# A change to a kernel

A Trainium2 kernel in raw Bass for eight cores. Each change is traced through the code before it is run; then its result is given, and at the end why.

## The inputs

From the reference program:

~~~python
kernel_name = 'mk_adaln_d1_jaxref_r8_c58ec4'
~~~

The reference program's inputs, by name, type and shape, before any split over the cores:

~~~text
L0_attn_x: float32 [8, 512, 128]
L0_attn_wq: float32 [1024, 128]
L0_attn_wk: float32 [1024, 128]
L0_attn_wv: float32 [1024, 128]
L0_attn_wo: float32 [128, 1024]
L0_ffn_g_shared: float32 [128]
L0_ffn_W1_s: float32 [2, 128, 512]
L0_ffn_b1_s: float32 [2, 512]
L0_ffn_W2_s: float32 [2, 512, 128]
L0_ffn_b2_s: float32 [2, 128]
L0_ffn_g_routed: float32 [128]
L0_ffn_W1_r: float32 [8, 128, 512]
L0_ffn_b1_r: float32 [8, 512]
L0_ffn_W2_r: float32 [8, 512, 128]
L0_ffn_b2_r: float32 [8, 128]
L0_ffn_centroids: float32 [128, 8]
L0_c: float32 [8, 128]
L0_wmod: float32 [128, 768]
~~~

## The kernel

This version passes the check below. Parts that the changes do not touch are left out, as marked.

~~~python
from contextlib import ExitStack
import concourse.bass as bass
from concourse import mybir
F32 = mybir.dt.float32
F32R = mybir.dt.float32r
ACT = mybir.ActivationFunctionType
ALU = mybir.AluOpType
AX = mybir.AxisListType
CORES = 8
P = 128
SEQ, C = 512, 128
CHUNKS, DH = 16, 64
PAIRS = CHUNKS // 2
GT = SEQ // CHUNKS
NPOS = GT * CHUNKS
GROUPS = SEQ // GT
QUADS, GQ = SEQ // P, P // GT
IT = NPOS // P
KQ = GQ * IT
TILES = QUADS * KQ
E_S, E_R, HID = 2, 8, 512
E = E_S + E_R
HT = HID // P
TOPK = 2
EPS_LN = 1e-5
EPS_RMS = float(2.0 ** -23)
EULER = 2.718281828459045
RING_S, RING_T, RING_P = 3, 2, 6
RING_H, RING_G, RING_Y, RING_W = 2, 4, 3, 2
EARLY = 6
T_LAG = 5
QK_AT, V_AT, Y_AT = (0, 4, 8, 12), (3, 7, 11, 15), (12, 13, 14, 15)
PV_AT = (12, 13, 13, 14, 16, 16, 17, 17)
O_AT = 18
TAIL, LAST_TAIL = 32, 77
LAST = 97
HALF_SEQ = SEQ // 2
E_HALVED = E_S + 1
UNITS = ([(e, h, t, HALF_SEQ) for t in (0, HALF_SEQ) for e in range(E_HALVED) for h in range(HT)]
         + [(e, h, 0, SEQ) for e in range(E_HALVED, E) for h in range(HT)])
NU, NA = len(UNITS), E_HALVED * HT
MOD_AT, MOD_STEP, SPLIT_AT, WARM = 3, 2, 14, 20
A_AT = (67, 74, 75) + tuple(range(77, 97))
ROUTE_STEP = 13
W2_LAG, SEL, Y_LAG, END = 4, -3, 5, 9
GATES_AT = NA + 9
SUMS = 1 + E_R
LOW = 32
def end_of(s):
    return NA + (E_S + s) * HT - 1
def sum_of(e):
    return max(0, e - E_S + 1)
def chain(eng, sem):
    seen = [0]
    def link(ins):
        seen[0] += 1
        ins.then_inc(sem, 1)
        eng.wait_ge(sem, seen[0])
    return link
def program(nc, dram):
    with ExitStack() as ctx:
        sem = lambda name: ctx.enter_context(nc.semaphore(name))
        sb = lambda name, shape, dt=F32: ctx.enter_context(nc.sbuf_tensor("t_" + name, shape, dt))
        psum = lambda name: ctx.enter_context(nc.psum_tensor(name, [P, 512], F32))
        ident, lower = sb("ident", [P, P]), sb("lower", [P, E_R, E_R])
        x, hT = sb("x", [P, QUADS, C]), sb("hT", [P, QUADS, P])
        mod = sb("mod", [P, 4, C])
        modT = sb("modT", [P, 3])
        unH, unL = sb("unH", [P, SEQ], F32R), sb("unL", [P, SEQ], F32R)
        wq, wk, wv, wo = (sb(name, [P, CHUNKS * DH]) for name in ("wq", "wk", "wv", "wo"))
# ... lines 71 to 76 left out
        wmod = raw[:].rearrange("p r k n -> p (r k n)")[:, 0:6 * C]
        stats, mv, rstd = sb("stats", [P, 6]), sb("mv", [P, QUADS, 2]), sb("rstd", [P, QUADS])
        sign, signT = sb("sign", [P, 2, C]), sb("signT", [P, 1])
        Q, KH, KL = (sb(name, [P, 2, GQ, NPOS], F32R) for name in ("Q", "KH", "KL"))
        V = sb("V", [P, 2, GQ, IT, DH])
        prob = sb("prob", [P, RING_P, NPOS])
        PT = sb("PT", [P, GQ, IT, NPOS])
        O = sb("O", [P, PAIRS, P])
# ... lines 85 to 87 left out
        euler, minus_half = sb("euler", [P, E_R]), sb("minus_half", [P, 1])
# ... lines 89 to 92 left out
        GH, GL = KH[:, 0], KL[:, 0]
        part, acc = PT[:, 1, 0:3, :], PT[:, 1, 3, :]
        w_late = {"w1H": Q[:, 0], "w1L": Q[:, 1], "w2H": KH[:, 1], "w2L": KL[:, 1]}
        def weights(name, e):
            return w_early[name][:, e, :] if e < EARLY else w_late[name][:, e - EARLY, :]
        bank_s = [psum("bank_s%d" % i) for i in range(RING_S)]
        bank_t = [psum("bank_t%d" % i) for i in range(RING_T)]
        bank_o, bank_qkv, bank_yu = psum("bank_o"), psum("bank_qkv"), psum("bank_yu")
        VW = IT * DH
        ps_y, ps_u = bank_yu[:, 0:C], bank_yu[:, C:2 * C]
        first_qk = (bank_qkv, bank_s[0], bank_s[1], bank_s[2])
        first_v = (bank_yu, bank_t[1], bank_t[0], bank_o)
        ps_mod, ps_modT, ps_z = bank_yu, bank_t[1][:, VW:VW + 3], (bank_o, bank_t[0], bank_t[0], bank_t[0])
        bank_h, bank_y = (bank_s[0], bank_s[1]), (bank_t[0], bank_t[1], bank_o)
        bank_g, bank_x, bank_back = (bank_qkv, bank_s[2]), bank_yu, (bank_yu, bank_s[0])
        c_loaded, small_loaded = sem("c_loaded"), sem("small_loaded")
        wmod_loaded = [sem("wmod_loaded%d" % i) for i in range(2)]
        x_loaded = [sem("x_loaded%d" % q) for q in range(QUADS)]
        wk_loaded = [sem("wk_loaded%d" % i) for i in range(2)]
        wq_loaded, wv_loaded, wo_loaded = sem("wq_loaded"), sem("wv_loaded"), sem("wo_loaded")
        expert_loaded = [sem("expert_loaded%d" % i) for i in range(RING_W)]
        const_ready, exp_c, silu_ready, modT_done, modT_ready, mod_done, mod_out, wq_ready, wo_ready = map(sem, (
            "const_ready", "exp_c", "silu_ready", "modT_done", "modT_ready", "mod_done", "mod_out", "wq_ready",
            "wo_ready"))
        mv_ready, rstd_ready, z_ready, zT_done, h_ready = map(sem, (
            "mv_ready", "rstd_ready", "z_ready", "zT_done", "h_ready"))
        qk_done, part_hi, part_lo, k_copied, v_done, v_ready = map(sem, (
            "qk_done", "part_hi", "part_lo", "k_copied", "v_done", "v_ready"))
        s_done, max_done, exp_done, rden_done, p_scaled, t_done, t_out, pv_done, o_dve, o_act, y_done = map(sem, (
            "s_done", "max_done", "exp_done", "rden_done", "p_scaled", "t_done", "t_out", "pv_done", "o_dve", "o_act",
            "y_done"))
        x_new, mv2_ready, rstd2_ready, u_ready, ms_ready, rr_ready, un_ready, x_out = map(sem, (
            "x_new", "mv2_ready", "rstd2_ready", "u_ready", "ms_ready", "rr_ready", "un_ready", "x_out"))
        unT_done, un_hi, un_lo, logit_done, logit_out, score_exp, cent_ready = map(sem, (
# ... lines 127 to 133 left out
        HALF = (slice(0, DH), slice(DH, P))
        def wait(eng, s, count):
            if count > 0:
                eng.wait_ge(s, count)
        def by_group(rows, bank):
            return bank[rows, :].rearrange("p (c g t) -> p c g t", c=4, g=GQ)
        def into_groups(buf, rows, par, half, odd):
            v = buf[rows, par, :, :].rearrange("p g (c o t) -> p o c g t", o=2, t=GT)
            return v[:, odd, 4 * half:4 * half + 4]
        def o_half(m, p, odd):
            slot = (2 * p + m) % GQ
            return (O[HALF[odd], :, slot * GT:(slot + 1) * GT],
                    bank_o[HALF[m], :].rearrange("p (c o t) -> p o c t", o=2, t=GT)[:, odd])
        def qk_bank(quad, f):
            return first_qk[f] if quad == 0 else bank_qkv
        def v_bank(quad, slot):
            return (first_v[slot] if quad == 0 else bank_qkv)[:, 0:VW]
        def tail_quad(k, offset):
            if k == LAST_TAIL + offset:
                return QUADS - 1
            q, r = divmod(k - TAIL - offset, KQ)
            return q if r == 0 and 0 <= q < QUADS - 1 else None
        def units_at(k):
            return [A_AT.index(k)] if k in A_AT else []
        def g_buffer(u):
            return prob[:, (TILES + u % RING_G) % RING_P, 0:UNITS[u][3]]
        LATE_UNITS = range(len(A_AT), NU + END)
        def pe_qk(pe, quad, f):
            w, half = (wk, wq)[f // 2], f % 2
            if quad == 0:
                pe.wait_ge(*((wk_loaded[f], 16) if f < 2 else (wq_ready, 1)))
            else:
                pe.wait_ge(v_ready, GQ * quad + f)
            pe.wait_ge(h_ready, quad + 1)
            for c in range(4):
                pair = 4 * half + c
                mm = pe.matmul(qk_bank(quad, f)[:, c * P:(c + 1) * P], w[:, pair * P:(pair + 1) * P], hT[:, quad, :],
                               start=True, stop=True)
            mm.then_inc(qk_done, 1)
        def pe_v(pe, quad, slot):
            if quad == 0 and slot == 0:
                pe.wait_ge(wv_loaded, 16)
            if quad == 0 and slot == 2:
                pe.wait_ge(h_ready, QUADS)
            if quad:
                pe.wait_ge(part_lo, 2 * (4 * quad + slot) + 2)
            rows = wv[:].rearrange("p (a c d) -> p c a d", c=4, d=DH)
            for c in range(4):
                mm = pe.matmul(v_bank(quad, slot)[c * GT:(c + 1) * GT, :], hT[:, quad, slot * GT:(slot + 1) * GT],
                               rows[:, c], start=True, stop=True, tile_position=(0, c * GT))
            mm.then_inc(v_done, 1)
        def pe_slot(pe, k):
            if k < TILES:
                quad, kq = divmod(k, KQ)
                par, slot, i = quad % 2, kq // IT, k % IT
                if kq == 0:
                    pe.wait_ge(part_lo, 8 * (quad + 1))
                    pe.wait_ge(k_copied, 64 * (quad + 1))
                wait(pe, exp_done, k - RING_S + 1)
                for part in (KH, KL):
                    mm = pe.matmul(bank_s[k % RING_S][:], Q[:, par, slot, i * P:(i + 1) * P], part[:, par, slot, :],
                                   start=(part is KH), stop=(part is KL))
                mm.then_inc(s_done, 1)
                if quad + 1 < QUADS and kq in V_AT:
                    pe_v(pe, quad + 1, V_AT.index(kq))
            kt = k - T_LAG
            if 0 <= kt < TILES:
                pe.wait_ge(p_scaled, kt + 1)
                wait(pe, t_out, kt - RING_T + 1)
                for a in range(IT):
                    mm = pe.transpose(bank_t[kt % RING_T][:, a * P:(a + 1) * P],
                                      prob[:, kt % RING_P, a * P:(a + 1) * P], ident[:])
                mm.then_inc(t_done, 1)
            for j, at in enumerate(PV_AT):
                p, r = divmod(k - at, 8)
                if r == 0 and 0 <= p < GROUPS // 2:
                    pe_pv(pe, p, j)
            quad, kq = divmod(k, KQ)
            if quad + 1 < QUADS and kq in QK_AT:
                pe_qk(pe, quad + 1, QK_AT.index(kq))
            quad, kq = k // KQ - 1, k % KQ
            if kq in Y_AT and 0 <= quad < QUADS:
                if kq == Y_AT[0]:
                    pe.wait_ge(o_dve, 4 * (quad + 1))
                    pe.wait_ge(o_act, 4 * (quad + 1))
                    wait(pe, logit_out, quad)
                    pe.wait_ge(wo_ready, 2)
                done = 2 * Y_AT.index(kq)
                for c in range(done, done + 2) if quad < QUADS - 1 else range(PAIRS) if done == 0 else ():
                    mm = pe.matmul(ps_y, O[:, c, :], wo[:, c * C:(c + 1) * C], start=(c == 0), stop=(c == PAIRS - 1),
                                   skip_group_check=True)
                if kq == Y_AT[-1 if quad < QUADS - 1 else 0]:
                    mm.then_inc(y_done, 1)
            quad = tail_quad(k, 6)
            if quad is not None:
                pe.wait_ge(un_ready, quad + 1)
                wait(pe, logit_out, quad)
                pe.transpose(ps_u, unq[:], ident[:]).then_inc(unT_done, 1)
            quad = tail_quad(k, 9)
            if quad is not None:
                if quad == 0:
                    pe.wait_ge(cent_ready, 1)
                pe.wait_ge(un_lo, quad + 1)
                cols = slice(quad * P, (quad + 1) * P)
                for n, (un, ce) in enumerate(((unH, centH), (unL, centH), (unH, centL))):
                    mm = pe.matmul(ps_u[:, 0:E_R], un[:, cols], ce[:], start=(n == 0), stop=(n == 2),
                                   skip_group_check=True)
                mm.then_inc(logit_done, 1)
            for u in units_at(k):
                pe_unit(pe, u)
# ... lines 244 to 258 left out
        def pe_unit(pe, u):
            if u < NU:
# ... lines 261 to 273 left out
                if u == GATES_AT:
                    pe.wait_ge(gate_ready, QUADS)
                    for q in range(QUADS):
                        mm = pe.transpose(bank_x[0:E_R, q * P:(q + 1) * P], gate[:, q, :], ident[:])
                    mm.then_inc(gT_done, 1)
            for s in range(1, SUMS):
                if u == end_of(s) - SEL:
# ... lines 281 to 283 left out
                    wait(pe, gate_out, s - 2)
                    pe.matmul(bank_g[s % 2][:], sel[:, s - 1, :], gT[:], start=True, stop=True).then_inc(gate_done, 1)
            v = u - W2_LAG
            if 0 <= v < NU:
# ... lines 288 to 301 left out
                for n_pass, (w, g) in enumerate((("w2H", GH), ("w2H", GL), ("w2L", GH))):
                    mm = pe.matmul(bank_y[s % RING_Y][:, t0:t0 + n], weights(w, e)[:, h * P:(h + 1) * P],
                                   g[:, v % RING_G, 0:n], start=bool(first and n_pass == 0),
                                   stop=bool(closes and n_pass == 2), skip_group_check=True)
                mm.then_inc(w2_done, 1)
        def back_at(q):
            return bank_back[q // 2][:, q % 2 * P:(q % 2 + 1) * P]
        def pe_back(pe):
# ... lines 310 to 317 left out
            for q in range(QUADS):
                mm = pe.matmul(back_at(q), last[:, q * P:(q + 1) * P], ident[:], start=False, stop=True,
                               is_transpose=True, skip_group_check=True)
                if q % 2:
                    mm.then_inc(back_done, 1)
        def act_qk(act, quad, f):
            for odd in range(2):
                act.wait_ge(qk_done, 4 * quad + f + 1)
                act.activation(into_groups((KH, Q)[f // 2], HALF[0], quad % 2, f % 2, odd),
                               by_group(HALF[odd], qk_bank(quad, f)), ACT.Copy).then_inc(part_hi, 1)
        def act_slot(act, k):
            if k < TILES:
                act.wait_ge(max_done, k + 1)
                wait(act, t_done, k - RING_P + 1)
                r = k % RING_P
                act.activation(prob[:, r, :], bank_s[k % RING_S][:], ACT.Exp, bias=nmax[:, r:r + 1],
                               accum_out=den[:, r:r + 1]).then_inc(exp_done, 1)
                quad, kq = divmod(k, KQ)
                if quad + 1 < QUADS and kq in QK_AT:
                    act_qk(act, quad + 1, QK_AT.index(kq))
            kt = k - T_LAG
            if 0 <= kt < TILES:
                g, i = divmod(kt, IT)
                act.wait_ge(t_done, kt + 1)
                if i == 0:
                    wait(act, pv_done, g // 2 - 1)
                act.activation(PT[:, g % GQ, :, i * P:(i + 1) * P],
                               bank_t[kt % RING_T][:].rearrange("p (a q) -> p a q", a=IT), ACT.Copy).then_inc(t_out, 1)
            p, r = divmod(k - O_AT, 8)
            if r == 0 and 0 <= p < GROUPS // 2:
                act.wait_ge(pv_done, p + 1)
                wait(act, y_done, p // 2)
                for odd in range(2):
                    o, sums = o_half(1, p, odd)
                    act.activation(o, sums, ACT.Copy).then_inc(o_act, 1)
            quad = tail_quad(k, 3)
            if quad is not None:
                act.wait_ge(u_ready, quad + 1)
                act.activation(sq[:], uq[:], ACT.Square, accum_out=ms[:]).then_inc(ms_ready, 1)
            quad = tail_quad(k, 7)
            if quad is not None:
                act.wait_ge(unT_done, quad + 1)
                act.activation(unH[:, quad * P:(quad + 1) * P], ps_u, ACT.Copy).then_inc(un_hi, 1)
            if k == TILES + 1:
                act.preload_act_table_set("gelu_and_others")
            for u in units_at(k):
                act_unit(act, u)
        def act_unit(act, u):
# ... lines 366 to 375 left out
            if 0 <= v < NU:
# ... lines 377 to 380 left out
                act.wait_ge(g_ready, v + 1)
                act.activation(GH[:, v % RING_G, 0:n], g_buffer(v), ACT.Copy).then_inc(g_hi, 1)
            if u == GATES_AT + 1:
                act.wait_ge(gT_done, 1)
                act.wait_ge(gT_zero, 1)
                act.activation(gT[0:E_R, :], bank_x[0:E_R, :], ACT.Copy).then_inc(gT_hi, 1)
        def dve_qk(dve, quad, f, odd):
            dve.wait_ge(part_hi, 2 * (4 * quad + f) + odd + 1)
            hi, lo = ((KH, KL), (Q, Q))[f // 2]
            dve.tensor_tensor(into_groups(lo, HALF[f // 2], quad % 2, f % 2, odd), by_group(HALF[odd], qk_bank(quad, f)),
                              into_groups(hi, HALF[0], quad % 2, f % 2, odd), ALU.subtract).then_inc(part_lo, 1)
        def dve_v(dve, quad, slot):
            dve.wait_ge(v_done, GQ * quad + slot + 1)
            wait(dve, pv_done, 2 * (quad - 2) + slot // 2 + 1)
            dve.tensor_copy(V[:, quad % 2, slot, :, :], v_bank(quad, slot).rearrange("p (a d) -> p a d", d=DH)
                            ).then_inc(v_ready, 1)
        def dve_slot(dve, link, k):
            if k < TILES:
                r = k % RING_P
                dve.wait_ge(s_done, k + 1)
                dve.tensor_reduce(nmax[:, r:r + 1], bank_s[k % RING_S][:], AX.X, ALU.max, negate=True
                                  ).then_inc(max_done, 1)
            if 1 <= k <= TILES:
                r = (k - 1) % RING_P
                dve.wait_ge(exp_done, k)
                dve.reciprocal(rden[:, r:r + 1], den[:, r:r + 1]).then_inc(rden_done, 1)
            quad, kq = divmod(k - 1, KQ)
            if 1 <= quad + 1 < QUADS and kq in QK_AT:
                for odd in range(2):
                    dve_qk(dve, quad + 1, QK_AT.index(kq), odd)
            quad, kq = divmod(k, KQ)
            if quad + 1 < QUADS and kq in V_AT:
                dve_v(dve, quad + 1, V_AT.index(kq))
            p, r = divmod(k - O_AT, 8)
            if r == 0 and 0 <= p < GROUPS // 2:
                dve.wait_ge(pv_done, p + 1)
                wait(dve, y_done, p // 2)
                for odd in range(2):
                    o, sums = o_half(0, p, odd)
                    dve.tensor_copy(o, sums).then_inc(o_dve, 1)
            dve_tail(dve, link, k)
            for u in units_at(k):
                dve_unit(dve, u)
        def dve_mod(dve, link, step):
# ... lines 425 to 440 left out
            if step in (6, 7):
                if step == 6:
                    dve.wait_ge(wo_loaded, 16)
                w = wo[:].rearrange("p (a c) -> p a c", c=C)[:, (step - 6) * PAIRS // 2:(step - 5) * PAIRS // 2]
                dve.tensor_tensor(w, w, mod[:, 0, :].unsqueeze(1).to_broadcast([P, PAIRS // 2, C]), ALU.mult
                                  ).then_inc(wo_ready, 1)
        def dve_tail(dve, link, k):
            quad = tail_quad(k, 0)
            if quad is not None:
                dve.wait_ge(y_done, quad + 1)
                wait(dve, x_out, quad)
                dve.tensor_tensor(xq[:], ps_y, x[:, quad, :], ALU.add).then_inc(x_new, 1)
                dve.wait_ge(x_new, quad + 1)
                link(dve.bn_stats(stats[:], xq[:]))
                dve.bn_aggr(mv2[:], stats[:]).then_inc(mv2_ready, 1)
            quad = tail_quad(k, 2)
            if quad is not None:
                dve.wait_ge(rstd2_ready, quad + 1)
                link(dve.tensor_scalar(uq[:], xq[:], mv2[:, 0:1], rstd2[:], ALU.subtract, ALU.mult))
                link(dve.tensor_tensor(uq[:], uq[:], mod[:, 2, :], ALU.mult))
                dve.tensor_tensor(uq[:], uq[:], mod[:, 1, :], ALU.add).then_inc(u_ready, 1)
            quad = tail_quad(k, 5)
            if quad is not None:
# ... lines 464 to 527 left out
        def split_step(pool, i):
# ... lines 529 to 542 left out
            if step == 4:
                pool.tensor_tensor(weights("w2L", e), w2, weights("w2H", e), ALU.subtract).then_inc(w_split, 1)
        pool_links = []
        def split_link(ins):
            pool_links[0](ins)
        def pool_slot(pool, k):
# ... lines 549 to 555 left out
            if quad is not None:
                pool.wait_ge(mv2_ready, quad + 1)
                pool_links[0](pool.tensor_scalar(rstd2[:], mv2[:, 1:2], EPS_LN, 1.0, ALU.add, ALU.mult))
                pool.tensor_tensor(rstd2[:], rstd2[:], minus_half[:], ALU.pow).then_inc(rstd2_ready, 1)
            quad = tail_quad(k, 4)
            if quad is not None:
                pool.wait_ge(ms_ready, quad + 1)
                pool_links[0](pool.tensor_scalar(rr[:], ms[:], C * EPS_RMS, 1.0, ALU.add, ALU.mult))
                pool.tensor_tensor(rr[:], rr[:], minus_half[:], ALU.pow).then_inc(rr_ready, 1)
                pool_links[0](pool.tensor_tensor(gu[:], uq[:], mod[:, 3, :], ALU.mult))
                pool.tensor_tensor(x[:, quad, :], xq[:], gu[:], ALU.add).then_inc(x_out, 1)
            quad = tail_quad(k, 11)
            if quad is not None:
                pool.wait_ge(logit_out, quad + 1)
                pool.tensor_tensor(score[:, quad, :], euler[:], neg_logit[:, quad, :], ALU.pow).then_inc(score_exp, 1)
            if k in SPLIT_SLOTS:
                split_step(pool, SPLIT_SLOTS.index(k))
        SPLIT_SLOTS = list(range(LAST))[SPLIT_AT::2][:5 * EARLY]
        def load_expert(eng, e):
            w1, w2, i = ("w1s", "w2s", e) if e < E_S else ("w1r", "w2r", e - E_S)
            done = expert_loaded[e % RING_W]
            eng.dma_start(raw[:, e % RING_W, 0, :], dram[w1][i]).then_inc(done, 16)
            eng.dma_start(raw[:, e % RING_W, 1, :].rearrange("p (h c) -> p h c", h=HT),
                          dram[w2][i].rearrange("(h p) c -> p h c", p=P)).then_inc(done, 16)
        def copy_keys(sp, quad):
            for half in range(2):
                for buf, ready in ((KH, part_hi), (KL, part_lo)):
                    sp.wait_ge(ready, 2 * (4 * quad + half) + 2)
                    cols = slice(8 * half * GT, 8 * (half + 1) * GT)
                    sp.dma_start(buf[HALF[1], quad % 2, :, cols].bitcast(F32),
                                 buf[HALF[0], quad % 2, :, cols].bitcast(F32)).then_inc(k_copied, 16)
        block = ctx.enter_context(nc.Block())
        @block.sync
        def _(sp):
            xr = dram["x"].rearrange("(q p) c -> p q c", p=P)
            sp.dma_start(x[:, 0, :], xr[:, 0, :]).then_inc(x_loaded[0], 16)
            sp.dma_start(wmod[:, 0:2 * C], dram["wmod"][:, 0:2 * C]).then_inc(wmod_loaded[0], 16)
            for i in range(2):
                cols = slice(i * 4 * P, (i + 1) * 4 * P)
                sp.dma_start(wk[:, cols], dram["wkT"][:, cols]).then_inc(wk_loaded[i], 16)
            sp.dma_start(wq[:], dram["wqT"]).then_inc(wq_loaded, 16)
            sp.dma_start(wv[:], dram["wvT"]).then_inc(wv_loaded, 16)
            sp.dma_start(wmod[:, 2 * C:], dram["wmod"][:, 2 * C:]).then_inc(wmod_loaded[1], 16)
            for name, t in (("cent", cent), ("g2", g2), ("b1", b1), ("b2T", b2T)):
                sp.dma_start(t[:], dram[name]).then_inc(small_loaded, 16)
            sp.dma_start(wo[:], dram["woT"]).then_inc(wo_loaded, 16)
            copy_keys(sp, 0)
            sp.wait_ge(mod_done, 2)
            for e in range(RING_W):
                load_expert(sp, e)
            nxt = RING_W
            for quad in range(1, QUADS):
                copy_keys(sp, quad)
                if quad == QUADS - 2:
                    sp.wait_ge(w_split, 2 * (nxt - RING_W + 1))
                    load_expert(sp, nxt)
                    nxt += 1
            for e in range(nxt, E):
                sp.wait_ge(w_split, 2 * (e - RING_W + 1))
                load_expert(sp, e)
            out = dram["out"].rearrange("(q p) c -> p q c", p=P)
            for i in range(2):
                half = slice(i * QUADS // 2, (i + 1) * QUADS // 2)
                sp.wait_ge(res_ready, i + 1)
                sp.dma_start(out[:, half, :], x[:, half, :]).then_inc(stored, 16)
            sp.wait_ge(stored, 32)
        @block.tensor
        def _(pe):
            pe.wait_ge(const_ready, 1)
            for i in range(WARM):
                pe.transpose(bank_s[0][:, 0:P], ident[:], ident[:])
            pe.wait_ge(wmod_loaded[0], 16)
            pe.wait_ge(z_ready, 1)
            pe.transpose(ps_z[0][:, 0:P], hT[:, 0, :], ident[:]).then_inc(zT_done, 1)
            pe.wait_ge(silu_ready, 1)
            for k in range(2):
                mm = pe.matmul(ps_modT[:, k:k + 1], wmod[:, k * C:(k + 1) * C], sc[:], start=True, stop=True)
            mm.then_inc(modT_done, 1)
            for f in range(4):
                pe_qk(pe, 0, f)
                if f == 1:
                    for q in range(1, QUADS):
                        pe.wait_ge(z_ready, q + 1)
                        mm = pe.transpose(ps_z[q][:, q * P:(q + 1) * P], hT[:, q, :], ident[:])
                    mm.then_inc(zT_done, 1)
            for slot in range(GQ):
                pe_v(pe, 0, slot)
            for k in range(LAST):
                pe_slot(pe, k)
                if k == MOD_AT:
                    pe.wait_ge(wmod_loaded[1], 16)
                    pe.wait_ge(silu_ready, 2)
                    pe.wait_ge(v_ready, 1)
                    pe.matmul(ps_mod[:], scB[:], wmod[:, 2 * C:6 * C], start=True, stop=True).then_inc(mod_done, 1)
                if k == MOD_AT + MOD_STEP:
                    pe.wait_ge(mod_out, 1)
                    pe.matmul(ps_mod[:, 0:1], wmod[:, 5 * C:6 * C], sc[:], start=True, stop=True).then_inc(mod_done, 1)
            for u in LATE_UNITS:
                pe_unit(pe, u)
            pe_back(pe)
        @block.scalar
        def _(act):
            act.preload_act_table_set("exp_and_others")
            act.dma_start(cT[:], dram["cT"]).then_inc(c_loaded, 16)
            xr = dram["x"].rearrange("(q p) c -> p q c", p=P)
            for q in range(1, QUADS):
                act.dma_start(x[:, q, :], xr[:, q, :]).then_inc(x_loaded[q], 16)
            act.wait_ge(c_loaded, 16)
            act.activation(ec[:], cT[:], ACT.Exp, scale=-1.0).then_inc(exp_c, 1)
            act.wait_ge(modT_ready, 1)
            for q in range(QUADS):
                act.wait_ge(zT_done, min(q, 1) + 1)
                act.activation(hT[:, q, :], ps_z[q][:, q * P:(q + 1) * P], ACT.Identity, scale=modT[:, 1:2],
                               bias=modT[:, 0:1]).then_inc(h_ready, 1)
                if q == 0:
                    for f in range(2):
                        act_qk(act, 0, f)
            for f in range(2, 4):
                act_qk(act, 0, f)
            for k in range(LAST):
                act_slot(act, k)
                if k == MOD_AT:
                    act.wait_ge(mod_done, 1)
                    act.activation(mod[:].rearrange("p k c -> p (k c)"), ps_mod[:], ACT.Copy).then_inc(mod_out, 1)
                if k == MOD_AT + MOD_STEP:
                    act.wait_ge(mod_done, 2)
                    act.activation(modT[:, 2:3], ps_mod[:, 0:1], ACT.Copy).then_inc(mod_out, 1)
            for u in LATE_UNITS:
                act_unit(act, u)
        @block.vector
        def _(dve):
            link = chain(dve, dve_chain)
            def statistics(q):
                dve.wait_ge(x_loaded[q], 16)
                wait(dve, mv_ready, q)
                link(dve.bn_stats(stats[:], x[:, q, :]))
                dve.bn_aggr(mv[:, q, :], stats[:]).then_inc(mv_ready, 1)
            def normalized(q):
                dve.wait_ge(mv_ready, q + 1)
                dve.wait_ge(rstd_ready, q + 1)
                dve.tensor_scalar(hT[:, q, :], x[:, q, :], mv[:, q, 0:1], rstd[:, q:q + 1], ALU.subtract, ALU.mult
                                  ).then_inc(z_ready, 1)
            statistics(0)
            dve.wait_ge(exp_c, 1)
            link(dve.tensor_scalar(ec[:], ec[:], 1.0, None, ALU.add))
            link(dve.reciprocal(ec[:], ec[:]))
            dve.tensor_tensor(sc[:], ec[:], cT[:], ALU.mult).then_inc(silu_ready, 1)
            normalized(0)
            dve.wait_ge(modT_done, 1)
            dve.tensor_copy(modT[:, 0:1], ps_modT[:, 0:1])
            dve.tensor_scalar(modT[:, 1:2], ps_modT[:, 1:2], 1.0, None, ALU.add).then_inc(modT_ready, 1)
            for q in range(1, QUADS):
                statistics(q)
            dve.wait_ge(silu_ready, 1)
            dve.tensor_copy(scB[:], sc[:].to_broadcast([P, P])).then_inc(silu_ready, 1)
            for q in range(1, QUADS):
                normalized(q)
            for f in range(4):
                for odd in range(2):
                    dve_qk(dve, 0, f, odd)
            for slot in range(GQ):
                dve_v(dve, 0, slot)
            for k in range(LAST):
                dve_slot(dve, link, k)
                if 0 <= k - MOD_AT - MOD_STEP - 1 < 8:
                    dve_mod(dve, link, k - MOD_AT - MOD_STEP - 1)
                if k == MOD_AT + 12:
                    dve.wait_ge(small_loaded, 64)
                    link(dve.tensor_copy(centH[:], cent[:]))
                    dve.tensor_tensor(centL[:], cent[:], centH[:], ALU.subtract).then_inc(cent_ready, 1)
                    dve.tensor_tensor(b2s[:], b2T[:, 0:1], b2T[:, 1:2], ALU.add)
                    dve.wait_ge(const_ready, 1)
                    dve.tensor_scalar(gT[:].rearrange("p (q c) -> p q c", q=QUADS),
                                      ident[:].unsqueeze(1).to_broadcast([P, QUADS, P]), 0.0, None, ALU.mult
                                      ).then_inc(gT_zero, 1)
                    dve.tensor_tensor(sel[:], ident[:, 0:E_R].unsqueeze(2).to_broadcast([P, E_R, P]),
                                      ident[:, LOW:LOW + E_R].unsqueeze(2).to_broadcast([P, E_R, P]), ALU.add
                                      ).then_inc(sel_ready, 1)
            for u in LATE_UNITS:
                dve_unit(dve, u)
            for i in range(2):
                half = slice(i * QUADS // 2, (i + 1) * QUADS // 2)
                dve.wait_ge(back_done, i + 1)
                dve.tensor_tensor(x[:, half, :], bank_back[i][:, 0:HALF_SEQ].rearrange(
                    "p (q c) -> p q c", c=C), x[:, half, :], ALU.add).then_inc(res_ready, 1)
        @block.gpsimd
        def _(pool):
            link = chain(pool, pool_chain)
            pool_links.append(link)
            link(pool.memset(ident[:], 0.0))
            pool.affine_select(out=ident[:], in_=ident[:], compare_op=ALU.not_equal, fill=1.0, base=0,
                               pattern=[[-1, P]], channel_multiplier=1).then_inc(const_ready, 1)
            link(pool.memset(minus_half[:], -0.5))
            for q in range(QUADS):
                pool.wait_ge(mv_ready, q + 1)
                link(pool.tensor_scalar(rstd[:, q:q + 1], mv[:, q, 1:2], EPS_LN, 1.0, ALU.add, ALU.mult))
                pool.tensor_tensor(rstd[:, q:q + 1], rstd[:, q:q + 1], minus_half[:], ALU.pow).then_inc(rstd_ready, 1)
            pool.wait_ge(wq_loaded, 16)
            pool.tensor_scalar(wq[:], wq[:], float(DH) ** -0.5, 1.0, ALU.mult, ALU.mult).then_inc(wq_ready, 1)
            link(pool.memset(lower[:], 1.0))
            pool.affine_select(out=lower[:], in_=lower[:], compare_op=ALU.is_gt, fill=0.0, base=0,
                               pattern=[[1, E_R], [-1, E_R]], channel_multiplier=0)
            pool.memset(euler[:], EULER)
            for k in range(LAST):
                pool_slot(pool, k)
            for i in range(5 * EARLY, 5 * E):
                split_step(pool, i)
            for s in range(1, SUMS - 1):
                pool.wait_ge(y_gated, s + 1)
                wait(pool, acc_done, s - 1)
                first = part[:, 0, :] if s == 1 else acc
                pool.tensor_tensor(acc, first, part[:, s % 3, :], ALU.add).then_inc(acc_done, 1)
def kernel(L0_attn_x, L0_attn_wq, L0_attn_wk, L0_attn_wv, L0_attn_wo, L0_ffn_g_shared, L0_ffn_W1_s, L0_ffn_b1_s,
           L0_ffn_W2_s, L0_ffn_b2_s, L0_ffn_g_routed, L0_ffn_W1_r, L0_ffn_b1_r, L0_ffn_W2_r, L0_ffn_b2_r,
# ... lines 770 to 788 left out
    dram = {k[:-5]: nc.dram_tensor(k, v.shape, F32, kind="ExternalInput").ap() for k, v in maps[0].items()}
    dram["out"] = nc.dram_tensor("out_dram", (SEQ, C), F32, kind="ExternalOutput").ap()
# ... lines 791 to 794 left out
~~~

## The check

Each version is built for the chip and then run in the instruction-level simulator with its race detector on. The run must end, and the outputs must be finite and agree with the reference within bounds. A version can fail by a data race, a semaphore race, a deadlock, NaN or inf, wrong values, a read of memory that it has not written, or a refusal by the build. The simulator fills memory that was never written with NaN and refuses most reads of bytes that still belong to an earlier tile.

## Change 1, to the kernel above

~~~diff
--- before.py
+++ after.py
@@ -30,6 +30,7 @@
 EARLY = 6
 T_LAG = 5
 QK_AT, V_AT, Y_AT = (0, 4, 8, 12), (3, 7, 11, 15), (12, 13, 14, 15)
+FIRST_V_AT = 1
 PV_AT = (12, 13, 13, 14, 16, 16, 17, 17)
 O_AT = 18
 TAIL, LAST_TAIL = 32, 77
@@ -100,24 +101,26 @@
         bank_o, bank_qkv, bank_yu = psum("bank_o"), psum("bank_qkv"), psum("bank_yu")
         VW = IT * DH
         ps_y, ps_u = bank_yu[:, 0:C], bank_yu[:, C:2 * C]
-        first_qk = (bank_qkv, bank_s[0], bank_s[1], bank_s[2])
-        first_v = (bank_yu, bank_t[1], bank_t[0], bank_o)
-        ps_mod, ps_modT, ps_z = bank_yu, bank_t[1][:, VW:VW + 3], (bank_o, bank_t[0], bank_t[0], bank_t[0])
+        first_k = (bank_s[0], bank_t[0], bank_t[1], bank_qkv)
+        first_q = (bank_yu, bank_s[2])
+        first_v = (bank_o[:, 0:VW], bank_o[:, VW:2 * VW], bank_t[1][:, 0:VW], bank_t[1][:, VW:2 * VW])
+        ps_mod, ps_modT, ps_z = bank_yu, bank_s[1][:, 0:2], bank_o
         bank_h, bank_y = (bank_s[0], bank_s[1]), (bank_t[0], bank_t[1], bank_o)
         bank_g, bank_x, bank_back = (bank_qkv, bank_s[2]), bank_yu, (bank_yu, bank_s[0])
         c_loaded, small_loaded = sem("c_loaded"), sem("small_loaded")
         wmod_loaded = [sem("wmod_loaded%d" % i) for i in range(2)]
-        x_loaded = [sem("x_loaded%d" % q) for q in range(QUADS)]
+        x_loaded = [sem("x_loaded%d" % i) for i in range(2)]
         wk_loaded = [sem("wk_loaded%d" % i) for i in range(2)]
-        wq_loaded, wv_loaded, wo_loaded = sem("wq_loaded"), sem("wv_loaded"), sem("wo_loaded")
+        wq_loaded = [sem("wq_loaded%d" % i) for i in range(2)]
+        wv_loaded, wo_loaded = sem("wv_loaded"), sem("wo_loaded")
         expert_loaded = [sem("expert_loaded%d" % i) for i in range(RING_W)]
         const_ready, exp_c, silu_ready, modT_done, modT_ready, mod_done, mod_out, wq_ready, wo_ready = map(sem, (
             "const_ready", "exp_c", "silu_ready", "modT_done", "modT_ready", "mod_done", "mod_out", "wq_ready",
             "wo_ready"))
         mv_ready, rstd_ready, z_ready, zT_done, h_ready = map(sem, (
             "mv_ready", "rstd_ready", "z_ready", "zT_done", "h_ready"))
-        qk_done, part_hi, part_lo, k_copied, v_done, v_ready = map(sem, (
-            "qk_done", "part_hi", "part_lo", "k_copied", "v_done", "v_ready"))
+        first_k_done, qk_done, part_hi, part_lo, k_copied, v_done, v_ready = map(sem, (
+            "first_k_done", "qk_done", "part_hi", "part_lo", "k_copied", "v_done", "v_ready"))
         s_done, max_done, exp_done, rden_done, p_scaled, t_done, t_out, pv_done, o_dve, o_act, y_done = map(sem, (
             "s_done", "max_done", "exp_done", "rden_done", "p_scaled", "t_done", "t_out", "pv_done", "o_dve", "o_act",
             "y_done"))
@@ -145,9 +148,9 @@
             return (O[HALF[odd], :, slot * GT:(slot + 1) * GT],
                     bank_o[HALF[m], :].rearrange("p (c o t) -> p o c t", o=2, t=GT)[:, odd])
         def qk_bank(quad, f):
-            return first_qk[f] if quad == 0 else bank_qkv
+            return first_q[f - 2] if quad == 0 else bank_qkv
         def v_bank(quad, slot):
-            return (first_v[slot] if quad == 0 else bank_qkv)[:, 0:VW]
+            return first_v[slot] if quad == 0 else bank_qkv[:, 0:VW]
         def tail_quad(k, offset):
             if k == LAST_TAIL + offset:
                 return QUADS - 1
@@ -158,11 +161,22 @@
         def g_buffer(u):
             return prob[:, (TILES + u % RING_G) % RING_P, 0:UNITS[u][3]]
         LATE_UNITS = range(len(A_AT), NU + END)
+        def pe_first_k(pe, n):
+            half, odd = divmod(n, 2)
+            if odd == 0:
+                pe.wait_ge(wk_loaded[half], 16)
+            pe.wait_ge(h_ready, 1)
+            for c in range(4):
+                chunk = 2 * (4 * half + c) + odd
+                for m in range(2):
+                    mm = pe.matmul(first_k[n][HALF[m], c * P:(c + 1) * P], wk[:, chunk * DH:(chunk + 1) * DH],
+                                   hT[:, 0, :], start=True, stop=True, tile_position=(0, m * DH))
+            mm.then_inc(first_k_done, 1)
         def pe_qk(pe, quad, f):
             w, half = (wk, wq)[f // 2], f % 2
             if quad == 0:
-                pe.wait_ge(*((wk_loaded[f], 16) if f < 2 else (wq_ready, 1)))
-            else:
+                pe.wait_ge(wq_ready, half + 1)
+            elif quad > 1 or f:
                 pe.wait_ge(v_ready, GQ * quad + f)
             pe.wait_ge(h_ready, quad + 1)
             for c in range(4):
@@ -173,7 +187,6 @@
         def pe_v(pe, quad, slot):
             if quad == 0 and slot == 0:
                 pe.wait_ge(wv_loaded, 16)
-            if quad == 0 and slot == 2:
                 pe.wait_ge(h_ready, QUADS)
             if quad:
                 pe.wait_ge(part_lo, 2 * (4 * quad + slot) + 2)
@@ -186,14 +199,21 @@
             if k < TILES:
                 quad, kq = divmod(k, KQ)
                 par, slot, i = quad % 2, kq // IT, k % IT
-                if kq == 0:
+                if k == 0:
+                    pe.wait_ge(part_lo, 6)
+                if k == 2:
+                    pe.wait_ge(part_lo, 8)
+                if quad and kq == 0:
                     pe.wait_ge(part_lo, 8 * (quad + 1))
-                    pe.wait_ge(k_copied, 64 * (quad + 1))
+                    pe.wait_ge(k_copied, 64 * quad)
                 wait(pe, exp_done, k - RING_S + 1)
                 for part in (KH, KL):
                     mm = pe.matmul(bank_s[k % RING_S][:], Q[:, par, slot, i * P:(i + 1) * P], part[:, par, slot, :],
                                    start=(part is KH), stop=(part is KL))
                 mm.then_inc(s_done, 1)
+                if k == FIRST_V_AT:
+                    for v in range(GQ):
+                        pe_v(pe, 0, v)
                 if quad + 1 < QUADS and kq in V_AT:
                     pe_v(pe, quad + 1, V_AT.index(kq))
             kt = k - T_LAG
@@ -322,9 +342,13 @@
                     mm.then_inc(back_done, 1)
         def act_qk(act, quad, f):
             for odd in range(2):
-                act.wait_ge(qk_done, 4 * quad + f + 1)
+                act.wait_ge(qk_done, 4 * quad + f - 1)
                 act.activation(into_groups((KH, Q)[f // 2], HALF[0], quad % 2, f % 2, odd),
                                by_group(HALF[odd], qk_bank(quad, f)), ACT.Copy).then_inc(part_hi, 1)
+        def act_first_k(act, n):
+            act.wait_ge(first_k_done, n + 1)
+            act.activation(into_groups(KH, slice(0, P), 0, *divmod(n, 2)), by_group(slice(0, P), first_k[n]), ACT.Copy
+                           ).then_inc(part_hi, 1)
         def act_slot(act, k):
             if k < TILES:
                 act.wait_ge(max_done, k + 1)
@@ -389,8 +413,12 @@
             hi, lo = ((KH, KL), (Q, Q))[f // 2]
             dve.tensor_tensor(into_groups(lo, HALF[f // 2], quad % 2, f % 2, odd), by_group(HALF[odd], qk_bank(quad, f)),
                               into_groups(hi, HALF[0], quad % 2, f % 2, odd), ALU.subtract).then_inc(part_lo, 1)
+        def dve_first_k(dve, n):
+            dve.wait_ge(part_hi, n + 1)
+            dve.tensor_tensor(into_groups(KL, slice(0, P), 0, *divmod(n, 2)), by_group(slice(0, P), first_k[n]),
+                              into_groups(KH, slice(0, P), 0, *divmod(n, 2)), ALU.subtract).then_inc(part_lo, 1)
         def dve_v(dve, quad, slot):
-            dve.wait_ge(v_done, GQ * quad + slot + 1)
+            dve.wait_ge(v_done, GQ * quad + slot + 1 if quad else slot - slot % 2 + 2)
             wait(dve, pv_done, 2 * (quad - 2) + slot // 2 + 1)
             dve.tensor_copy(V[:, quad % 2, slot, :, :], v_bank(quad, slot).rearrange("p (a d) -> p a d", d=DH)
                             ).then_inc(v_ready, 1)
@@ -409,6 +437,9 @@
                 for odd in range(2):
                     dve_qk(dve, quad + 1, QK_AT.index(kq), odd)
             quad, kq = divmod(k, KQ)
+            if k == FIRST_V_AT:
+                for v in range(GQ):
+                    dve_v(dve, 0, v)
             if quad + 1 < QUADS and kq in V_AT:
                 dve_v(dve, quad + 1, V_AT.index(kq))
             p, r = divmod(k - O_AT, 8)
@@ -589,17 +620,18 @@
         def _(sp):
             xr = dram["x"].rearrange("(q p) c -> p q c", p=P)
             sp.dma_start(x[:, 0, :], xr[:, 0, :]).then_inc(x_loaded[0], 16)
-            sp.dma_start(wmod[:, 0:2 * C], dram["wmod"][:, 0:2 * C]).then_inc(wmod_loaded[0], 16)
             for i in range(2):
                 cols = slice(i * 4 * P, (i + 1) * 4 * P)
                 sp.dma_start(wk[:, cols], dram["wkT"][:, cols]).then_inc(wk_loaded[i], 16)
-            sp.dma_start(wq[:], dram["wqT"]).then_inc(wq_loaded, 16)
+            sp.dma_start(x[:, 1:QUADS, :], xr[:, 1:QUADS, :]).then_inc(x_loaded[1], 16)
+            for i in range(2):
+                cols = slice(i * 4 * P, (i + 1) * 4 * P)
+                sp.dma_start(wq[:, cols], dram["wqT"][:, cols]).then_inc(wq_loaded[i], 16)
             sp.dma_start(wv[:], dram["wvT"]).then_inc(wv_loaded, 16)
             sp.dma_start(wmod[:, 2 * C:], dram["wmod"][:, 2 * C:]).then_inc(wmod_loaded[1], 16)
             for name, t in (("cent", cent), ("g2", g2), ("b1", b1), ("b2T", b2T)):
                 sp.dma_start(t[:], dram[name]).then_inc(small_loaded, 16)
             sp.dma_start(wo[:], dram["woT"]).then_inc(wo_loaded, 16)
-            copy_keys(sp, 0)
             sp.wait_ge(mod_done, 2)
             for e in range(RING_W):
                 load_expert(sp, e)
@@ -626,20 +658,19 @@
                 pe.transpose(bank_s[0][:, 0:P], ident[:], ident[:])
             pe.wait_ge(wmod_loaded[0], 16)
             pe.wait_ge(z_ready, 1)
-            pe.transpose(ps_z[0][:, 0:P], hT[:, 0, :], ident[:]).then_inc(zT_done, 1)
+            pe.transpose(ps_z[:, 0:P], hT[:, 0, :], ident[:]).then_inc(zT_done, 1)
             pe.wait_ge(silu_ready, 1)
             for k in range(2):
                 mm = pe.matmul(ps_modT[:, k:k + 1], wmod[:, k * C:(k + 1) * C], sc[:], start=True, stop=True)
             mm.then_inc(modT_done, 1)
-            for f in range(4):
+            for n in range(4):
+                pe_first_k(pe, n)
+            for f in range(2, 4):
                 pe_qk(pe, 0, f)
-                if f == 1:
-                    for q in range(1, QUADS):
-                        pe.wait_ge(z_ready, q + 1)
-                        mm = pe.transpose(ps_z[q][:, q * P:(q + 1) * P], hT[:, q, :], ident[:])
-                    mm.then_inc(zT_done, 1)
-            for slot in range(GQ):
-                pe_v(pe, 0, slot)
+            pe.wait_ge(z_ready, QUADS)
+            for q in range(1, QUADS):
+                mm = pe.transpose(ps_z[:, q * P:(q + 1) * P], hT[:, q, :], ident[:])
+            mm.then_inc(zT_done, 1)
             for k in range(LAST):
                 pe_slot(pe, k)
                 if k == MOD_AT:
@@ -657,21 +688,19 @@
         def _(act):
             act.preload_act_table_set("exp_and_others")
             act.dma_start(cT[:], dram["cT"]).then_inc(c_loaded, 16)
-            xr = dram["x"].rearrange("(q p) c -> p q c", p=P)
-            for q in range(1, QUADS):
-                act.dma_start(x[:, q, :], xr[:, q, :]).then_inc(x_loaded[q], 16)
+            act.dma_start(wmod[:, 0:2 * C], dram["wmod"][:, 0:2 * C]).then_inc(wmod_loaded[0], 16)
             act.wait_ge(c_loaded, 16)
             act.activation(ec[:], cT[:], ACT.Exp, scale=-1.0).then_inc(exp_c, 1)
             act.wait_ge(modT_ready, 1)
             for q in range(QUADS):
                 act.wait_ge(zT_done, min(q, 1) + 1)
-                act.activation(hT[:, q, :], ps_z[q][:, q * P:(q + 1) * P], ACT.Identity, scale=modT[:, 1:2],
+                act.activation(hT[:, q, :], ps_z[:, q * P:(q + 1) * P], ACT.Identity, scale=modT[:, 1:2],
                                bias=modT[:, 0:1]).then_inc(h_ready, 1)
                 if q == 0:
-                    for f in range(2):
-                        act_qk(act, 0, f)
-            for f in range(2, 4):
-                act_qk(act, 0, f)
+                    for n in range(4):
+                        act_first_k(act, n)
+                    act_qk(act, 0, 2)
+            act_qk(act, 0, 3)
             for k in range(LAST):
                 act_slot(act, k)
                 if k == MOD_AT:
@@ -686,21 +715,18 @@
         def _(dve):
             link = chain(dve, dve_chain)
             def statistics(q):
-                dve.wait_ge(x_loaded[q], 16)
+                dve.wait_ge(x_loaded[min(q, 1)], 16)
                 wait(dve, mv_ready, q)
                 link(dve.bn_stats(stats[:], x[:, q, :]))
                 dve.bn_aggr(mv[:, q, :], stats[:]).then_inc(mv_ready, 1)
-            def normalized(q):
-                dve.wait_ge(mv_ready, q + 1)
-                dve.wait_ge(rstd_ready, q + 1)
-                dve.tensor_scalar(hT[:, q, :], x[:, q, :], mv[:, q, 0:1], rstd[:, q:q + 1], ALU.subtract, ALU.mult
-                                  ).then_inc(z_ready, 1)
             statistics(0)
             dve.wait_ge(exp_c, 1)
             link(dve.tensor_scalar(ec[:], ec[:], 1.0, None, ALU.add))
             link(dve.reciprocal(ec[:], ec[:]))
             dve.tensor_tensor(sc[:], ec[:], cT[:], ALU.mult).then_inc(silu_ready, 1)
-            normalized(0)
+            dve.wait_ge(rstd_ready, 1)
+            dve.tensor_scalar(hT[:, 0, :], x[:, 0, :], mv[:, 0, 0:1], rstd[:, 0:1], ALU.subtract, ALU.mult
+                              ).then_inc(z_ready, 1)
             dve.wait_ge(modT_done, 1)
             dve.tensor_copy(modT[:, 0:1], ps_modT[:, 0:1])
             dve.tensor_scalar(modT[:, 1:2], ps_modT[:, 1:2], 1.0, None, ALU.add).then_inc(modT_ready, 1)
@@ -708,13 +734,11 @@
                 statistics(q)
             dve.wait_ge(silu_ready, 1)
             dve.tensor_copy(scB[:], sc[:].to_broadcast([P, P])).then_inc(silu_ready, 1)
-            for q in range(1, QUADS):
-                normalized(q)
-            for f in range(4):
+            for n in range(4):
+                dve_first_k(dve, n)
+            for f in range(2, 4):
                 for odd in range(2):
                     dve_qk(dve, 0, f, odd)
-            for slot in range(GQ):
-                dve_v(dve, 0, slot)
             for k in range(LAST):
                 dve_slot(dve, link, k)
                 if 0 <= k - MOD_AT - MOD_STEP - 1 < 8:
@@ -746,12 +770,20 @@
             pool.affine_select(out=ident[:], in_=ident[:], compare_op=ALU.not_equal, fill=1.0, base=0,
                                pattern=[[-1, P]], channel_multiplier=1).then_inc(const_ready, 1)
             link(pool.memset(minus_half[:], -0.5))
-            for q in range(QUADS):
-                pool.wait_ge(mv_ready, q + 1)
-                link(pool.tensor_scalar(rstd[:, q:q + 1], mv[:, q, 1:2], EPS_LN, 1.0, ALU.add, ALU.mult))
-                pool.tensor_tensor(rstd[:, q:q + 1], rstd[:, q:q + 1], minus_half[:], ALU.pow).then_inc(rstd_ready, 1)
-            pool.wait_ge(wq_loaded, 16)
-            pool.tensor_scalar(wq[:], wq[:], float(DH) ** -0.5, 1.0, ALU.mult, ALU.mult).then_inc(wq_ready, 1)
+            for first, last in ((0, 1), (1, QUADS)):
+                pool.wait_ge(mv_ready, last)
+                link(pool.tensor_scalar(rstd[:, first:last], mv[:, first:last, 1], EPS_LN, 1.0, ALU.add, ALU.mult))
+                pool.tensor_tensor(rstd[:, first:last], rstd[:, first:last],
+                                   minus_half[:].to_broadcast([P, last - first]), ALU.pow).then_inc(rstd_ready, 1)
+            pool.wait_ge(rstd_ready, 2)
+            for q in range(1, QUADS):
+                pool.tensor_scalar(hT[:, q, :], x[:, q, :], mv[:, q, 0:1], rstd[:, q:q + 1], ALU.subtract, ALU.mult
+                                   ).then_inc(z_ready, 1)
+            for i in range(2):
+                cols = slice(i * 4 * P, (i + 1) * 4 * P)
+                pool.wait_ge(wq_loaded[i], 16)
+                pool.tensor_scalar(wq[:, cols], wq[:, cols], float(DH) ** -0.5, 1.0, ALU.mult, ALU.mult
+                                   ).then_inc(wq_ready, 1)
             link(pool.memset(lower[:], 1.0))
             pool.affine_select(out=lower[:], in_=lower[:], compare_op=ALU.is_gt, fill=0.0, base=0,
                                pattern=[[1, E_R], [-1, E_R]], channel_multiplier=0)
~~~

### Trace

1. The diff, in its order.
- `FIRST_V_AT = 1` is new. Quad 0 banks move: `first_k` = s0, t0, t1, qkv; `first_q` = yu, s2; `first_v` = halves of o and t1; `ps_z` = o; `ps_modT` = s1.
- `x_loaded` shrinks to two semaphores, `wq_loaded` becomes two, `first_k_done` is new.
- `pe_first_k` writes K twice, once per partition half. `pe_qk` serves quad 0 only for f = 2, 3, and quad 1 f = 0 loses its `v_ready` wait. `pe_v` waits `h_ready` 4 at slot 0.
- `pe_slot` gets `part_lo` waits of 6 and 8, shifts `k_copied` by 64, and issues quad 0's V at k = 1.
- `act_qk` counts `f - 1`; `act_first_k`, `dve_first_k` and a paired `v_done` wait are added; DVE drains V at k = 1.
- SP: x for quads 1 to 3 in one DMA, wq in halves, `copy_keys(sp, 0)` gone. Activation loads the first wmod part.
- Prologues of PE, ACT and DVE are reordered. Pool makes rstd in two batches and z for quads 1 to 3, then scales wq in halves.

2. Shapes of the new K path. For n = 1, half = 0 and odd = 1, so c = 0 gives chunk 1, wk columns 64:128; n = 3, c = 3 gives chunk 15, columns 960:1024. The old code took pair columns `pair*P` and its odd half from output partitions 64:128, which is the same chunk. M = 64 outputs start at partitions 0 and 64 with `tile_position=(0, m * DH)`, matching column positions. `into_groups(KH, slice(0, P), 0, *divmod(n, 2))` is [128, 4, 4, 32] and `by_group` is the same.

3. Who fills KH and KL partitions 64:128 for quad 0 without the copy? `act_first_k` and `dve_first_k` write all 128 partitions, and both halves come from the same product. Chunks with (half, odd) = (0,0), (0,1), (1,0), (1,1) cover all 512 columns. For quad 1, four DMAs raise `k_copied` to 64 and the wait is `64 * quad` = 64; quad 3 waits 192 of 192. The copies' `part_hi` waits of 10 and 12 still need the right base, counted next.

4. Counts. `part_hi` gets 4 from `act_first_k`, then 2 + 2, total 8; `dve_first_k` waits 1 to 4 and `dve_qk(0, 2, 0)` waits 2*2+0+1 = 5, the last 8. `part_lo` also ends at 8. `qk_done` gets 2 in quad 0: f = 2 waits 1, f = 3 waits 2; quad 1 f = 0 waits 3; quad 3 f = 3 waits 14, the total 2 + 12. All agree.

5. Does k = 0 read unfinished Q? `part_lo` 6 covers all K and Q's half 0, chunks 0 to 7, columns 0:256. k = 0 and 1 read columns 0:128 and 128:256. k = 2 reads 256:384 and first waits 8. The bounds are exact.

6. Banks at their first reuse.
- s0: the warm-up transposes and `first_k[0]` are both PE writes; k = 0 follows `part_lo` 6, so ACT and DVE have read it.
- s1: DVE reads `ps_modT` before `modT_ready`; ACT waits that before `h_ready`, and PE waits `h_ready` before k = 1.
- s2: `first_q[1]` is closed by `part_lo` 8.
- yu: Q's half 0 is drained by `part_lo` 6, well before `ps_mod` at k = 3.
- qkv: `pe_qk(1, 0)` at k = 0 has no `v_ready` wait. Could it overwrite K's fourth piece? That piece is drained at `part_lo` 4, and PE has already waited 6. Its `h_ready` 2 wait remains. f = 1 at k = 4 waits `v_ready` 5, after `pe_v(1, 0)` at k = 3.

7. bank_o. The q = 0 transpose is read by ACT before `h_ready` 1; PE writes columns 128:512 after `pe_first_k` waited that value. ACT reads q = 1 to 3 after `zT_done` 2, and `pe_v(0, 0)` waits `h_ready` 4. No simultaneous access remains.

8. V pairs share a bank. Could DVE read slot 0 while PE writes slot 1? `slot - slot % 2 + 2` gives 2, 2, 4, 4, so the pair is complete first. The Trainium skill says a start flag clears written-bits over the whole bank, not data; each V product is a single matmul, so nothing is lost. t1's former K contents are drained at `part_lo` 3. The first transpose into t1 is kt = 1 at k = 6; PE waited `v_ready` 5 at k = 4, so all four V copies have finished. `bank_o` for PV comes at k = 12, behind the same wait.

9. z moved to Pool. z_ready has two incrementing engines; can the wait of 1 be met by Pool? Pool's increments need `mv_ready` 4; DVE runs `statistics(1)` only behind `modT_done`, which PE signals after its `z_ready` 1 wait. PE then waits 4, all increments. Pool reads x behind DVE's `x_loaded[1]` wait through `mv_ready`, and rstd behind `rstd_ready` 2. For q = 0, DVE's mv read follows `rstd_ready` 1, itself after `mv_ready` 1. ACT overwrites hT only after `zT_done`.

10. Pool operands: rstd and mv slices are [128, 3], `minus_half` is broadcast to [128, 3], all SBUF; the in-place power follows a `link` wait. The Trainium skill asks for a semaphore between Pool instructions where another core's partitions are read; these keep their partitions, and `link` and the `rstd_ready` 2 wait order the ones that depend on each other. wq halves are 0:512 and 512:1024, each with its own load semaphore; PE's waits of 1 and 2 match.

11. Is there a cycle? PE's first Q waits on Pool's wq, which needs `mv_ready` 4; DVE reaches it after `modT_done`, already issued. ACT blocks in `act_qk(0, 2)` until PE's `qk_done` 1, needing nothing further from ACT. DVE is in `dve_first_k` meanwhile, fed by ACT. PE's z transposes need Pool only, then ACT finishes h and `act_qk(0, 3)`. At k = 1 DVE waits for V; PE gets there with `part_lo` 6, `h_ready` 4 and `wv_loaded`, and k = 1 has no positive `exp_done` wait. DVE's earlier `dve_qk(1, 0)` needs `pe_qk(1, 0)` and ACT's slot 0, whose `max_done` 1 is already issued. It drains.

12. DMAs. wmod's first part on ACT's queue goes to columns disjoint from SP's part; PE waits `wmod_loaded[0]`. Experts overwrite raw after `mod_done` 2, later than both reads. x for quads 1 to 3 fills [128, 3, 128] in one DMA whose semaphore reaches 16 once.

13. Later parity reuse: `copy_keys(sp, 2)` rewrites quad 0's upper halves. It waits `part_hi` 18 and `part_lo` 18, both behind quad 2's projection on PE, issued after quad 0's last score matmul; those matmuls complete in order. `pe_pv` is partly unseen, but `v_ready` keeps its totals.

14. Weighing: no printed place yields a fault. The riskiest access is `pe_qk(1, 0)` into `bank_qkv` without its former wait, closed by `pe.wait_ge(part_lo, 6)` at k = 0. The next is the t1 transpose, closed by `v_ready` 5. The forecast is a pass.

Verdict before the run: it passes the check (chance of passing: 87 in 100).

### Result

The version passed the check. It also gave the right result on a Trainium2 chip.

## Why change 1 passed

A near version failed with a data race:

~~~text
PsumBankConflict: PSUM bank conflict (core 0): DVE READ(bank_o) and the earlier PE WRITE(bank_o) both use PSUM bank 5, partitions 0-31, and nothing orders them: the earlier instruction is PE instruction #79 and engine DVE is only synchronized with PE instructions through #78.
Prior Instruction I-222 :  PE Matmult out=[dt.float32@bank_o_set+256:[[512, 32], [1, 256]]] in=[dt.float32@t_wv_set:[[1024, 128], [256, 4], [1, 64]], dt.float32@t_hT_set+32:[[512, 128], [1, 32]]] start_tensor_calc=True stop_tensor_calc=True tile_size=(128, 32) tile_position=(0, 0) 
[cut]
~~~

From that version to this one:

~~~diff
--- before.py
+++ after.py
@@ -419,5 +419,5 @@
                               into_groups(KH, slice(0, P), 0, *divmod(n, 2)), ALU.subtract).then_inc(part_lo, 1)
         def dve_v(dve, quad, slot):
-            dve.wait_ge(v_done, GQ * quad + slot + 1)
+            dve.wait_ge(v_done, GQ * quad + slot + 1 if quad else slot - slot % 2 + 2)
             wait(dve, pv_done, 2 * (quad - 2) + slot // 2 + 1)
             dve.tensor_copy(V[:, quad % 2, slot, :, :], v_bank(quad, slot).rearrange("p (a d) -> p a d", d=DH)
~~~

The easiest place to break was quad 0's V drain. `first_v` puts two slots in the halves of one bank: slots 0 and 1 in `bank_o`, slots 2 and 3 in `bank_t[1]`. Disjoint columns do not make that safe. The Trainium skill's PSUM page says two engines on the same bank and quadrant collide whatever the address.

PE issues the slots back to back at k = 1, one `v_done` increment each. The near version's DVE waited 1, 2, 3, 4, so it could copy slot 0 after increment 1 while PE was writing slot 1. The message shows that: PE Matmult I-222, PE instruction #79, writes `bank_o_set+256`, the second half, at tile position (0, 0). DVE is synchronized only through #78. #79 is slot 1's first matmul, so #78 is slot 0's last, the one that carries `v_done` increment 1. The DVE read is therefore slot 0's copy, although its own line is cut.

The passing line waits for `slot - slot % 2 + 2`, that is 2, 2, 4, 4, so both slots of a bank are written before either is read. Quads 1 to 3 keep the old count: their slots all use `bank_qkv`, but they are issued at separate `V_AT` places, and later writes there wait on `v_ready` or `part_lo`.

The other reuses close too: `part_lo` 6 guards `bank_qkv`, and `v_ready` 5 comes before the transpose into `bank_t[1]`.

The trace in hindsight. The forecast was right. Step 8 decided it: it asked whether DVE could read slot 0 while PE writes slot 1, and recounted the new waits as 2, 2, 4, 4, exactly the one line that separates the two versions. Steps 6 to 8 closed the other bank reuses that they name, and steps 4, 5 and 9 the counts. No step traces `bank_t[0]`: its K piece is drained by `part_lo` 6, before the first transpose into it at k = 5.

The result settles the doubt of step 13, which left `pe_pv` partly unseen: no race there is reported. The chip run gave right values, so the removed `v_ready` wait and the new K path did no harm in that run.

To carry over. When a change packs two matmul outputs into column halves of one PSUM bank, check that each reader on another engine waits for the last write to the whole bank, not only for its own half, unless the write to the other half itself waits for that read.
